# A change to a kernel

A Trainium2 kernel in raw Bass. Each change is traced through the code before it is run; then its result is given, and at the end why.

## The inputs

From the reference program:

~~~python
kernel_name = 'mk_xattn_ffn_d4_seqx_r8_631e70'
~~~

The reference program's inputs, by name, type and shape:

~~~text
x: float32 [64, 64, 128]
ctx_1024: float32 [64, 64, 128]
mask_Bx1xSxS2_ff0: float32 [64, 1, 64, 64]
L0_xattn_wq: float32 [128, 128]
L0_xattn_bq: float32 [128]
L0_xattn_wk: float32 [128, 128]
L0_xattn_bk: float32 [128]
L0_xattn_wv: float32 [128, 128]
L0_xattn_bv: float32 [128]
L0_xattn_wo: float32 [128, 128]
L0_xattn_bo: float32 [128]
L0_xattn_time_decay: float32 []
L0_ffn_router_w: float32 [8, 128]
L0_ffn_w1: float32 [8, 128, 512]
L0_ffn_w2: float32 [8, 512, 128]
L1_ffn_gate_w: float32 [8, 128]
L1_ffn_gate_b: float32 [8]
L1_ffn_W1: float32 [8, 128, 512]
L1_ffn_b1: float32 [8, 512]
L1_ffn_W2: float32 [8, 512, 128]
L1_ffn_b2: float32 [8, 128]
L2_xattn_wq: float32 [128, 16, 8]
L2_xattn_wk: float32 [128, 16, 8]
L2_xattn_wv: float32 [128, 16, 8]
L2_xattn_wo: float32 [16, 8, 128]
L2_ffn_weight: float32 [128, 128]
L2_ffn_bias: float32 [128]
L3_xattn_W_qa: float32 [8, 128, 128]
L3_xattn_b_qa: float32 [8, 128]
L3_xattn_W_ka: float32 [8, 128, 128]
L3_xattn_b_ka: float32 [8, 128]
L3_xattn_W_va: float32 [8, 128, 128]
L3_xattn_b_va: float32 [8, 128]
L3_xattn_W_qt: float32 [8, 128, 128]
L3_xattn_b_qt: float32 [8, 128]
L3_xattn_W_kt: float32 [8, 128, 128]
L3_xattn_b_kt: float32 [8, 128]
L3_xattn_W_vt: float32 [8, 128, 128]
L3_xattn_b_vt: float32 [8, 128]
L3_xattn_W_o: float32 [8, 128, 128]
L3_xattn_b_o: float32 [8, 128]
L3_xattn_W_ffn: float32 [8, 128, 128]
L3_xattn_b_ffn: float32 [8, 128]
L3_xattn_gamma: float32 [8, 128]
L3_xattn_beta: float32 [8, 128]
L3_xattn_gating_factor: float32 [8]
L3_ffn_scale: float32 [128]
L3_ffn_centroids: float32 [8, 128]
L3_ffn_up_w: float32 [8, 128, 512]
L3_ffn_down_w: float32 [8, 256, 128]
~~~

## The kernel

This version passes the check below. Parts that the changes do not touch are left out, as marked.

~~~python
from contextlib import ExitStack
import concourse.bass as bass
from concourse import mybir
ALU = mybir.AluOpType
ACT = mybir.ActivationFunctionType
F32 = mybir.dt.float32
AX_X = mybir.AxisListType.X
NT = 32
NP = 16
SMALL = 2.0 ** -40
NBK = 8
NEG = -1000000000.0
MAGIC = 12582912.0
RW = 128
HALF = 14
PARTS = ((0, HALF), (HALF, NT))
SLOTS = [2 * (b - a) + 7 for a, b in PARTS]
NS = sum(SLOTS)
GROUPS = [(c, min(4, end - c)) for start, end in ((0, SLOTS[0]), (SLOTS[0], NS)) for c in range(start, end, 4)]
GA = -(-SLOTS[0] // 4)
NGF = len(GROUPS)
GROUP_OF = {c + j: g for g, (c, n) in enumerate(GROUPS) for j in range(n)}
PARTS1 = ((0, 16), (16, 24), (24, NT))
EARLY = 24
PARTN = 112
RANGE = 3 * PARTN
HALF3 = 16
RW3 = 257
PARTS3 = ((0, HALF3), (HALF3, NT))
# ... lines 30 to 33 left out
NG3 = len(GROUPS3)
NO3 = 8
GROUP3_OF = {c + j: g for g, (c, n) in enumerate(GROUPS3) for j in range(n)}
SQ = ["L0q", "L0k", "L0v", "L0o", "L2q", "L2k", "L2v", "L2o", "q0", "q0r", "q1", "q1r", "k0", "k0r", "k1", "k1r",
      "va", "vt", "o3", "ffn3"]
# ... lines 39 to 45 stand in the diff
    def __init__(self, sem, by, counts):
        self.sem, self.by, self.up = sem, by, (sem, by)
        self.first, total = {}, 0
# ... lines 49 to 51 left out
    def at(self, stage, i):
        return self.by * (self.first[stage] + i + 1)
class Eng:
    def __init__(self, e, own):
        self.e, self.own, self.n, self.met, self.prev = e, own, 0, {}, None
    def wait_ge(self, sig, stage, i):
        if i >= 0 and self.met.get(sig.sem.name, 0) < sig.at(stage, i):
            self.met[sig.sem.name] = sig.at(stage, i)
            self.e.wait_ge(sig.sem, sig.at(stage, i))
    def after(self, n):
        if self.met.get(self.own.name, 0) < n:
            self.met[self.own.name] = n
            self.e.wait_ge(self.own, n)
    def tick(self, ins):
        ins.then_inc(self.own, 1)
        self.n += 1
        return self.n
# ... lines 69 to 72 left out
    def raises(self, ins, sig, stage, i):
        ins.then_inc(*sig.up)
        self.prev = (sig.sem, sig.at(stage, i))
    def step(self, f, *a, **k):
        self.after(self.n)
        return self.tick(f(*a, **k))
def build(nc, x, ctx_in, mask, wsq, rows, consts, wq2, w1a, w2a, w1b, w2b, b1, b2, upw, dnw, out):
    with ExitStack() as es:
        def sb(name, shape, dt=F32):
            return es.enter_context(nc.sbuf_tensor(name, shape, dt))
        def psum(name, n):
            return es.enter_context(nc.psum_tensor(name, [128, n], F32))
        def sig(name, by=1, **counts):
            return Sig(es.enter_context(nc.semaphore(name)), by, counts)
        V, S, G, T = nc.vector, nc.scalar, nc.gpsimd, nc.tensor
        rows3 = sb("rows3", [128, NT, RW3])
        XA, X = rows3[:, :, 0:128], rows3[:, :, 128:256]
# ... lines 90 to 96 left out
        K = {"ident": k_ident[:, :]}
        for names, tile_ in ((SMALLS, k_small), (WIDES, k_wide)):
            at = 0
# ... lines 100 to 102 left out
        at = sum(CST[n] for n in SMALLS)
        C = k_small[:, at:at + len(COL)]
        M = k_small[:, at + len(COL):at + len(COL) + 8 * len(SM)].rearrange("p (n e) -> p n e", e=8)
        zero = sb("zero", [128, 8 * RW + 1])
# ... lines 107 to 116 left out
        uni = sb("uni", [128, 12288])
        Qx = sb("Qx", [128, 2048])
# ... lines 119 to 125 left out
        gb2 = sb("gb2", [128, 1024])
# ... lines 127 to 155 left out
        su = [uni[:, 8192 + 128 * i:8320 + 128 * i] for i in range(9)]
# ... lines 157 to 161 left out
        rt = sb("rt", [128, 3400])
        rts = sb("rts", [128, 64])
        trash = sb("trash", [128, 64])
        gaps, gaps1 = sb("gaps", [128, NT]), sb("gaps1", [128, NT])
        etF = [sb(f"etF{i}", [128, 48], mybir.dt.int32) for i in range(2)]
# ... lines 167 to 175 stand in the diff
        idxT = sb("idxT", [128, NG3, 4], mybir.dt.uint32)
        idxS = sb("idxS", [128, NT, 2], mybir.dt.uint32)
        idxG = sb("idxG", [128, NT, 2], mybir.dt.uint32)
# ... lines 179 to 181 left out
        b0, b1p, b2p = psum("b0", 512), psum("b1", 512), psum("b2", 512)
# ... lines 183 to 187 left out
        ident, ones, tri = K["ident"], K["ones"], K["tri"]
# ... lines 189 to 207 left out
        ld_ctx = [sig(f"ld_ctx{q}", 16, su=1) for q in range(4)]
        ld_wa, ld_rows, ld_rest = sig("ld_wa", 16, su=1), sig("ld_rows", 16, su=1), sig("ld_rest", 16, su=2)
# ... lines 210 to 221 stand in the diff
        sent = gathered
        f_c0 = sig("f_c0", F1=EARLY)
        s_eo, s_exp, s_zero = sig("s_eo", su=1), sig("s_exp", su=1), sig("s_zero", su=2)
        s_tr, s_cc, s_bv, s_bo = sig("s_tr", su=8), sig("s_cc", su=8), sig("s_bv", su=1), sig("s_bo", su=1)
# ... lines 226 to 234 left out
        b_Kx, b_Vc, b_xr = (sig(n, A0=NP, A1=NP, A2=NP) for n in ("b_Kx", "b_Vc", "b_xr"))
# ... lines 236 to 242 left out
        c_xb, c_ks, c_qs, c_Vt, c_Vc, c_y, c_ve2, c_rs2, c_N, c_Nc, c_Z, c_xz = (
            sig(n, A3=NP) for n in ("c_xb", "c_ks", "c_qs", "c_Vt", "c_Vc", "c_y", "c_ve2", "c_rs2", "c_N", "c_Nc", "c_Z", "c_xz"))
        c_K, c_rk, c_Q, c_rq, c_Kx = (sig(n, A3=2 * NP) for n in ("c_K", "c_rk", "c_Q", "c_rq", "c_Kx"))
# ... lines 246 to 257 stand in the diff
        f_dn, f_yo = sig("f_dn", F0=NS, F1=16, F3=NS3), sig("f_yo", F0=NGF, F1=16, F3=NG3)
        q_nm, q_z, q_ab, q_out, q_Y, q_xr = (sig(n, F2=NBK) for n in ("q_nm", "q_z", "q_ab", "q_out", "q_Y", "q_xr"))
        n_fx, n_xs, n_nx = (sig(n, F3=NP) for n in ("n_fx", "n_xs", "n_nx"))
        n_tab, n_ht, n_hcA, n_hcV = sig("n_tab", F0=2, F3=2), sig("n_ht", F3=NS3), sig("n_hcA", F3=NS3 // 2), sig("n_hcV", F3=NS3 - NS3 // 2)
        own = {n: es.enter_context(nc.semaphore(n + "_own")) for n in ("sp", "pool", "act", "dve", "pe")}
        KINDS = {"A0": 0, "A1": 1, "A2": 2, "A3": 3}
        NEXT = {"A0": "F0", "A1": "F1", "A2": "F2", "A3": "F3"}
        def sp_setup(q):
            q.e.dma_start(ident[:, :], consts["ident"]).then_inc(*ld_id.up)
# ... lines 267 to 272 left out
            q.e.dma_start(k_wide[:, :], consts["wide"]).then_inc(*ld_rest.up)
            q.e.dma_start(W[:, 4:len(SQ), :], wsq[:, 4:len(SQ), :]).then_inc(*ld_rest.up)
            for i in range(1, 4):
                q.e.dma_start(cin[:, 8 * i:8 * i + 8, :], cv[:, 8 * i:8 * i + 8, :]).then_inc(*ld_ctx[i].up)
# ... lines 277 to 284 stand in the diff
            q.e.dma_start(SP["F1"][1][0:128, :], zero[:, 0:128]).then_inc(*zeroed.up)
            q.e.dma_start(SP["F3"][0].rearrange("(p r) d -> p r d", p=128),
                          zero[:, 8 * RW + 1 - RW3:8 * RW + 1].unsqueeze(1).to_broadcast([128, NS3, RW3])).then_inc(*zeroed.up)
        def sp_values(q, v):
            q.wait_ge(b_Vc, "A1", v - 4)
            for h in range(2):
                q.e.dma_start(values_of(v)[64 * h:64 * h + 64], cvk[:, 4 * v:4 * v + 4, :]).then_inc(*ld_v[v % 4].up)
        def sp_weights(q, L, wa, wb, dst2):
            for e in range(8):
                q.e.dma_start(W1[:, e, :], wa[e]).then_inc(*ld_w[e].up)
# ... lines 295 to 302 stand in the diff
            o = uni[:, 9216 + 512 * (i % 2):][:, 0:128 * n]
            q.wait_ge(f_yo, L, i)
# ... lines 305 to 314 stand in the diff
                q.wait_ge(f_et, L, i - 4)
                q.e.dma_start(ring1(i), SP[L][0][8192 + RANGE * i:8192 + RANGE * (i + 1), :].rearrange("(p c) d -> p c d", c=3)
                              ).then_inc(*fetched[i % 4].up)
            for i in range(16):
                to = SP[L][1][128 + RANGE * i:128 + RANGE * (i + 1), :]
                q.wait_ge(f_yo, L, i)
                q.e.dma_start(to.rearrange("(c p) d -> p c d", c=3) if i < 8 else to.rearrange("(p c) d -> p c d", c=3),
# ... lines 322 to 337 stand in the diff
                q.wait_ge(scat[h], L, PARTS3[h][1] - PARTS3[h][0] - 1)
                sp_fetch(q, L, g, *GROUPS3[g])
# ... lines 340 to 342 left out
            for i in range(NO3):
                q.wait_ge(sent[i], L, sum(n for _, n in GROUPS3[i::NO3]) - 1)
        def sp_program(e):
            q = Eng(e, own["sp"])
            sp_setup(q)
# ... lines 348 to 356 stand in the diff
            q.e.dma_start(B1[:, :, :], b1).then_inc(*ld_bias.up)
            q.e.dma_start(b2r[:, :, :], b2.unsqueeze(0).to_broadcast([128, 8, 128])).then_inc(*ld_bias.up)
            sp_rows(q, "F1")
            sp_sparse(q, "F1")
            q.e.dma_start(big2[:, 0:2048].rearrange("p (t k) -> p t k", t=NT), mv_).then_inc(*ld_mask.up)
            q.wait_ge(m_rs, "F2", NBK - 1)
# ... lines 363 to 369 stand in the diff
        def values_of(v):
            return uni[:, 10240 + 512 * (v % 4):10752 + 512 * (v % 4)].rearrange("p (n d) -> p n d", n=4)
        def choices_of(F, t):
            return (1,) if F == "F1" and t < EARLY else (0, 1)
        def fetch_of(F, v, c):
            if F == "F0":
                return v // 2
            return 3 + EARLY // 8 + (v // 2 if c else (v - EARLY // 2) // 2)
        def ring1(i):
            return uni[0:PARTN, 9728 + 512 * (i % 4):10112 + 512 * (i % 4)].rearrange("p (c d) -> p c d", c=3)
        def rows1(i):
            return uni[0:PARTN, 7168 + 512 * (i % 2):7552 + 512 * (i % 2)].rearrange("p (c d) -> p c d", c=3)
        def ring_of(L, i, n):
            wide = RW3 if L == "F3" else RW
            return uni[:, 4 * wide * (i % 4):][:, 0:wide * n].rearrange("p (c d) -> p c d", c=n)
# ... lines 385 to 400 left out
        def xT_of(g):
            return uni[:, 8192 + 512 * (g % 2):][:, 0:512]
        def part_of(c):
            return int(c >= SLOTS[0])
# ... lines 405 to 410 stand in the diff
        def places1(h):
            t0, t1 = PARTS1[h]
            at = 8192 if h == 0 else PARTN * (t0 - PARTS1[0][1])
            return uni[:, at:at + PARTN * (t1 - t0)].rearrange("p (t n) -> p t n", n=PARTN)
# ... lines 415 to 446 left out
        def pe_sums(p):
# ... lines 448 to 453 left out
            T.transpose(bS[:, 640:768], su[5], ident[:, :]).then_inc(*s_sums.up)
        def pe_ranks(p, L, h):
            o, n = ranks_at(h)
            both = rt[:, 640:640 + n]
            if h == 0:
                p.wait_ge(b_Vc, "A0", HALF // 2 + 5)
# ... lines 460 to 465 stand in the diff
            def turn(g):
                c, n = GROUPS[g]
                pe_turn(p, L, g, n)
            def up(c):
# ... lines 470 to 476 left out
                ins.then_inc(*f_up.up)
            def down(c):
# ... lines 479 to 481 left out
                p.wait_ge(f_yo, L, g - 2)
# ... lines 483 to 486 left out
            p.wait_ge(b_xr, "A0", NP - 1)
# ... lines 488 to 490 left out
            for i in range(NS + 2):
                if i < NS:
# ... lines 493 to 497 left out
                    if i == SLOTS[0]:
                        turn(GA)
                    if i == GROUPS[g][0] + 1 and g + 1 < NGF and g + 1 != GA:
                        turn(g + 1)
# ... lines 502 to 507 stand in the diff
            kind, F = KINDS[L], NEXT[L]
# ... lines 509 to 521 left out
            def QK(v):
# ... lines 523 to 528 left out
                T.matmul(b1p[:, 256:512], w_(f"L{kind}q"), pxT[v % 2], start=True, stop=True).then_inc(*b_QK.up)
            def VP(v):
                rhs = w_(f"L{kind}v")
                p.wait_ge(b_Vc, L, v - 1)
# ... lines 533 to 596 left out
            def XT(t):
# ... lines 598 to 600 left out
                T.transpose(b7[:, 288:416], XA[:, t, 0:128], ident[:, :]).then_inc(*t_xT.up)
            def LG(t):
                p.wait_ge(t_xc, F, t)
                T.matmul(b7[:, 416 + 8 * (t % 2):424 + 8 * (t % 2)], xT1[t % 2][:, :], sm(f"r{kind}"), start=True, stop=True).then_inc(*t_lg.up)
            for s in range(-2, NT + (9 if kind < 2 else 5)):
# ... lines 606 to 632 left out
                    AV(s - 2)
                if s % 2 == 0 and pair(s // 2 + 1):
# ... lines 635 to 640 stand in the diff
                    for g in LATER[s]:
                        pe_context(p, g)
        def pe_cross(p, L):
# ... lines 644 to 651 left out
            def KR(v, g):
# ... lines 653 to 657 left out
                T.matmul(b1p[:, 256:512], w_(f"k{g}r"), keys, start=True, stop=True).then_inc(*c_K.up)
            def QR(v, g):
# ... lines 660 to 663 left out
                T.matmul(b1p[:, 256:512], w_(f"q{g}r"), xxT[v % 2], start=True, stop=True).then_inc(*c_Q.up)
# ... lines 665 to 774 left out
        def pe_centre(p, L, t, seen):
# ... lines 776 to 778 left out
            T.transpose(b7[:, 288:416], XA[:, t, :], ident[:, :]).then_inc(*t_xT.up)
# ... lines 780 to 782 left out
        def pe_ranks3(p, L, h):
            o, n = ranks3_at(h)
            picks = rt[:, 640:640 + n]
            if h == 0:
                p.wait_ge(c_rq, "A3", 2 * NP - 1)
            p.wait_ge(f_oh, L, h)
            T.matmul(o[:, 0:n], ones[:, :], picks, start=True, stop=True)
# ... lines 790 to 796 stand in the diff
            ins.then_inc(*f_et.up)
        def pe_ranks1(p, L, h):
# ... lines 799 to 801 left out
            p.wait_ge(f_oh, L, 2 * h)
            T.matmul(counts, ones[:, :], picks, start=True, stop=True)
            T.matmul(before, tri[:, :], picks, start=True, stop=True).then_inc(*f_rk.up)
        def pe_table1(p, L, h):
            t0, t1 = PARTS1[h]
            p.wait_ge(f_oh, L, 2 * h + 1)
            for t in range(t0, t1):
                ins = T.matmul(table1(h), place1(t), expert1(t), start=t == t0, stop=t == t1 - 1)
            if h == len(PARTS1) - 1:
                ins.then_inc(*f_rk.up)
        def pe_sparse(p, L):
            def turn(i):
                if i < 8:
                    p.wait_ge(gathered[i], L, 2)
                else:
                    p.wait_ge(fetched[i % 4], L, (i - 8) // 4)
# ... lines 818 to 820 left out
                ins.then_inc(*f_et.up)
# ... lines 822 to 877 left out
        def pe_nearest(p, L):
            xT3 = [turned3(i) for i in range(2)]
            _, hm, hT = zip(*(hidden3(i) for i in range(3)))
# ... lines 881 to 959 left out
        def act_pairs(a, L, after):
            kind, F = KINDS[L], NEXT[L]
# ... lines 962 to 1249 left out
        def act_nearest(a, L):
            gs, _, hT = zip(*(hidden3(i) for i in range(3)))
# ... lines 1252 to 1333 left out
            d.tick(V.tensor_scalar(dec[:, :], K["dist"], col("td"), -1.0, ALU.mult, ALU.mult))
            d.step(V.tensor_tensor, eo[:, 0:2], K["jm"][:, 0:2], K["jm"][:, 2:4], ALU.add)
# ... lines 1336 to 1359 left out
            d.tick(V.tensor_scalar(trash[:, :], K["DS"][:, 0:64], K["DG"], None, ALU.add))
            d.tick(V.tensor_scalar(token, K["chunk"][:, 0:NT], 128.0, K["DG"], ALU.mult, ALU.add))
            for i in range(4):
                d.tick(V.memset(lnq[i][:, 2:6:3], 1e-5))
            d.tick(V.tensor_scalar(cbias[:, :], K["causal"], 1.0, None, ALU.subtract))
            d.tick(V.tensor_copy(km16t[:, 0:1], K["km16"][:, 0:1]))
# ... lines 1366 to 1368 left out
            d.step(V.tensor_scalar, km16t[:, 1:2], K["km16"][:, 1:2], ratio[:, 2:3], None, ALU.mult)
# ... lines 1370 to 1382 left out
        def dve_combine(d, F, v):
            for c in choices_of(F, 2 * v):
                for i in range(2):
                    n = 4 * (v % 2) + 2 * c + i
                    x_ = X[:, 2 * v + i, :]
                    d.wait_ge(gathered[n], F, fetch_of(F, v, c))
                    d.after(d.n - 1 if c and 0 in choices_of(F, 2 * v) else d.n)
                    ins = V.scalar_tensor_tensor(x_, gb[n], gt[:, 2 * v + i, c:c + 1], x_, ALU.mult, ALU.add)
                    if c == 0 or i == 0:
                        d.tick(ins)
            ins.then_inc(*b_cb.up)
        def dve_first(d, t):
            d.wait_ge(gathered[t % 8], "F1", 3 + t // 8)
            V.scalar_tensor_tensor(X[:, t, :], gb[t % 8], gt[:, t, 0:1], X[:, t, :], ALU.mult, ALU.add).then_inc(*f_c0.up)
        def dve_route(d, L, h):
            t0, t1 = PARTS[h]
            nt = t1 - t0
            n = 8 * nt
            at = [0]
# ... lines 1402 to 1407 left out
            w_, rk, to = take(320)[:, 0:2 * n], take(160)[:, 0:n], take(160)[:, 0:n]
            pos = take(40)[:, 0:2 * nt]
# ... lines 1410 to 1418 left out
            def wide_(a):
                return a.to_broadcast([128, nt, 8])
            def over(a):
# ... lines 1422 to 1428 stand in the diff
                yield go(V.tensor_tensor, by(q_), by(q_), over(sm("revi")), ALU.mult)
                yield go(V.tensor_reduce, code, by(q_), AX_X, ALU.max)
                yield go(V.tensor_tensor, oh3[:, :, 8 * c:8 * c + 8], by(q_), wide_(code), ALU.is_equal)
                if c == 0:
                    yield go(V.scalar_tensor_tensor, by(lg2), oh3[:, :, 0:8], -1e30, lg, ALU.mult, ALU.add)
# ... lines 1434 to 1440 stand in the diff
            k = 0
            for st in (1, 2, 4, 8, 16):
                if st < nt:
# ... lines 1444 to 1454 left out
            yield go(V.tensor_tensor, by(to), by(rk), over(at_), ALU.add)
            if h:
                yield go(V.tensor_tensor, by(rk), by(rk), over(carry_), ALU.add)
# ... lines 1458 to 1466 stand in the diff
            yield go(V.tensor_scalar, ch, ch, 7.0, None, ALU.min)
# ... lines 1468 to 1471 left out
            V.tensor_scalar(idxG[:, t0:t1, :].rearrange("p t c -> p (t c)"), pos, -8064.0, K["DG"], ALU.add, ALU.max).then_inc(*f_gt.up)
# ... lines 1473 to 1475 left out
            if h == 0:
                yield go(V.tensor_tensor, gap, m2, m1, ALU.subtract)
            else:
# ... lines 1479 to 1484 stand in the diff
                    return
        def dve_choices(d, L, route, then):
            def down(g):
                c, n = GROUPS[g]
                y = YB[g % 2][:, 0:128 * n].rearrange("p (c d) -> p c d", c=n)
                o = uni[:, 9216 + 512 * (g % 2):][:, 0:128 * n].rearrange("p (c d) -> p c d", c=n)
                d.wait_ge(f_dn, L, c + n - 1)
                if g >= 2:
# ... lines 1493 to 1500 stand in the diff
                    d.step(V.reciprocal, gt[:, :, 0:1], gaps1[:, :].unsqueeze(2))
                    d.step(V.tensor_tensor, gt[:, :, 1:2], gt[:, :, 0:1], gaps[:, :].unsqueeze(2), ALU.mult)
# ... lines 1503 to 1514 left out
        def dve_pairs(d, L, pending=None, route=None):
            kind, F = KINDS[L], NEXT[L]
# ... lines 1517 to 1625 left out
            def NM(w):
                m = fm[w % 4]
                d.wait_ge(t_rs, F, w)
                V.scalar_tensor_tensor(m[:, 8:10], fmq[w % 4][:, 0:4:3], -1.0, m[:, 6:8], ALU.mult, ALU.mult).then_inc(*t_nm.up)
            def LC(w):
                lg = lgS[:, 16 * w:16 * w + 16]
                d.wait_ge(t_lg, F, 2 * w + 1)
# ... lines 1633 to 1638 left out
            for s in range(-6, NT + (9 if kind < 2 else 7)):
# ... lines 1640 to 1658 left out
                    MA(s - 7)
                if s % 2 == 0 and kind < 2 and pair(s // 2 - 3):
# ... lines 1661 to 1666 stand in the diff
                            advance(part, 8)
                if kind == 1 and s == PARTS1[0][1] + 16:
# ... lines 1669 to 1808 left out
        def dve_route3(d, L, h):
            t0, t1 = PARTS3[h]
            nt = t1 - t0
# ... lines 1812 to 1822 left out
            def over(a):
                return a.unsqueeze(1).to_broadcast([128, nt, 8])
# ... lines 1825 to 1866 left out
        def dve_route1(d, L, h):
            t0, t1 = PARTS1[h]
            nt = t1 - t0
            n, wd = 8 * nt, 16 * nt
            last = h == len(PARTS1) - 1
            lg2, q_, oh, w_, rk, to = rt[:, 0:n], rt[:, 128:128 + n], *(rt[:, i:i + wd] for i in (256, 512, 768, 1024))
            pos = rt[:, 1280:1280 + 2 * nt]
# ... lines 1874 to 1880 left out
            def over(a):
                return a.unsqueeze(1).to_broadcast([128, nt, a.shape[1]])
# ... lines 1883 to 1910 left out
            yield go(V.tensor_tensor, by(to, 16), by(rk, 16), over(K["e1"][:, :]), ALU.add)
# ... lines 1912 to 1918 left out
            V.tensor_tensor(idxS[:, t0:t1, :].rearrange("p t c -> p (t c)"), pos, trash[:, 2 * t0:2 * t1], ALU.max).then_inc(*f_is.up)
            yield False
            d.after(d.n)
            V.tensor_scalar(idxG[:, t0:t1, :].rearrange("p t c -> p (t c)"), pos, -8064.0, K["DG"], ALU.add, ALU.max).then_inc(*f_gt.up)
            yield False
            if last:
                d.wait_ge(f_rk, L, 3)
                yield go(V.tensor_reduce, tabF[0:PARTN, :].unsqueeze(2), bS[0:PARTN, 0:72].rearrange("p (h k) -> p k h", h=3), AX_X, ALU.add)
                d.after(d.n)
                V.tensor_copy(tabI[0:PARTN, :], tabF[0:PARTN, :]).then_inc(*f_gt.up)
# ... lines 1929 to 1936 left out
            else:
                d.after(d.n)
                V.tensor_tensor(gaps[:, t0:t1].unsqueeze(2), m2, m1, ALU.subtract).then_inc(*f_ls.up)
                yield True
        def dve_table1(d, L, h):
            t0, t1 = PARTS1[h]
            nt = t1 - t0
            pos = rt[:, 1280:1280 + 2 * nt].rearrange("p (t c) -> p t c", c=2)[:, :, 0:1]
# ... lines 1945 to 1959 stand in the diff
            def up(i):
# ... lines 1961 to 1964 left out
                for j in (0, 2):
                    d.wait_ge(f_up, L, 4 * i + j)
                    V.tensor_scalar(h[:, j, 0:RANGE], HB[j][:, 0:RANGE], B1[:, e, j:j + 1], 0.0, ALU.add, ALU.max).then_inc(*f_hV.up)
            def down(i):
                y = YB[i % 2][0:PARTN, 0:384].rearrange("p (c d) -> p c d", c=3)
                d.wait_ge(f_dn, L, i)
                if i >= 2:
                    d.wait_ge(stored[i % 2], L, i // 2 - 1)
                V.tensor_tensor(rows1(i), y, b2r[0:PARTN, i % 8, :].unsqueeze(1).to_broadcast([PARTN, 3, 128]), ALU.add).then_inc(*f_yo.up)
# ... lines 1974 to 1987 left out
        def dve_qlin(d, L, after):
            def blk(t):
                return t.rearrange("p (n k) -> p n k", k=32)
            def over(t):
                return t.unsqueeze(2).to_broadcast([128, 16, 32])
# ... lines 1993 to 2098 left out
        def dve_program(e):
# ... lines 2100 to 2112 left out
            first = dve_route3(d, "F3", 0)
# ... lines 2114 to 2124 left out
        def pool_moments(g, F, B):
            mb = mvb[B]
            g.wait_ge(m_ve, F, B)
            g.alone()
            g.raises(G.tensor_tensor(mb[:, 12:16], mb[:, 8:12], sm("nh")[:, 0:4], ALU.pow), m_rs, F, B)
        def pool_gather(g, L, stage, t):
            v, i = t // 2, t % 2
            rows_ = SP[L][1][0:128 * (SLOTS[0] + 1), :] if L == "F0" and t < HALF else SP[L][1]
            g.wait_ge(b_cb, stage, v - 2)
            if L == "F1":
                g.wait_ge(f_c0, L, EARLY - 1)
            for c in choices_of(L, t):
                n = 4 * (v % 2) + 2 * c + i
                G.indirect_dma_start(gb[n], None, rows_,
                                     bass.IndirectOffsetOnAxis(ap=idxG[:, t, c:c + 1], axis=0)).then_inc(*gathered[n].up)
        def pool_pairs(g, L, after, pending=None):
            kind, F = KINDS[L], NEXT[L]
            after()
            if kind == 0:
                for i in range(3):
# ... lines 2145 to 2147 left out
                    g.step(G.memset, v5[0:64, :, :, 0, 8:9], 1.0)
                    g.after(g.n)
# ... lines 2150 to 2156 stand in the diff
                m = lnp[v % 4]
                g.wait_ge(b_ve, L, v)
# ... lines 2159 to 2188 left out
            def RM(w):
                m = fm[w % 4]
                g.wait_ge(t_ve, F, w)
                g.alone()
                g.raises(G.tensor_tensor(m[:, 6:8], fmq[w % 4][:, 6:8], sm("nh")[:, 0:2], ALU.pow), t_rs, F, w)
            for s in range(-9, NT + 7):
                if pending == "F0" and s + 9 == HALF:
                    for i in range(2):
                        g.wait_ge(stored[i], pending, NGF // 2 - 1)
                if pending and tile(s + 9) and not (pending == "F0" and s + 9 < HALF):
# ... lines 2199 to 2207 left out
                    pool_moments(g, NEXT[L], (s - 7) // 4)
                if s % 2 == 0 and kind < 2 and pair(s // 2 - 3):
# ... lines 2210 to 2218 stand in the diff
        def pool_cross(g, L):
            g.wait_ge(b_AV, "A2", NT - 1)
# ... lines 2221 to 2276 left out
            for s in range(-8, NT + 9):
# ... lines 2278 to 2293 left out
                if s in EARLY3:
# ... lines 2295 to 2319 stand in the diff
                    for t in range(2 * i + 16, 2 * i + 18):
                        pool_scatter(g, L, t, 1, 2)
                g.wait_ge(f_et, L, i - 4)
                for j in range(3):
                    G.indirect_dma_start(ring1(i)[:, j, :], None, rows_of_tokens,
                                         bass.IndirectOffsetOnAxis(ap=tabI[0:PARTN, 3 * i + j:3 * i + j + 1], axis=0)).then_inc(*gathered[i].up)
            for i in range(2):
                g.wait_ge(stored[i], L, 3)
            for t in range(EARLY):
                g.wait_ge(f_c0, L, t - 8)
                G.indirect_dma_start(gb[t % 8], None, SP[L][1][0:128 + 8 * RANGE, :],
                                     bass.IndirectOffsetOnAxis(ap=idxG[:, t, 0:1], axis=0)).then_inc(*gathered[t % 8].up)
        def pool_nearest(g, L):
            to = out.rearrange("b s d -> (b s) d")
            for i in range(NG3):
# ... lines 2335 to 2337 left out
                g.wait_ge(f_yo, L, i)
# ... lines 2339 to 2341 left out
        def pool_program(e):
# ... lines 2343 to 2347 left out
            pool_pairs(g, "A2", lambda: g.wait_ge(f_yo, "F1", 15), "F1")
# ... lines 2349 to 2352 left out
        def _(e):
            sp_program(e)
        @block.gpsimd
        def _(e):
            pool_program(e)
        @block.scalar
        def _(e):
            act_program(e)
        @block.vector
        def _(e):
            dve_program(e)
        @block.tensor
        def _(e):
            pe_program(e)
def kernel(**inp):
# ... lines 2368 to 2391 left out
    wide = np.broadcast_to
# ... lines 2393 to 2404 left out
    cst = {
# ... lines 2406 to 2408 left out
        "causal": (np.arange(64)[None, :] <= (p % 64)[:, None]).astype(f),
        "km8": ((p % 32)[:, None] // 8 == np.arange(4)[None, :]).astype(f),
# ... lines 2411 to 2417 stand in the diff
    }
# ... lines 2419 to 2436 left out
~~~

## The check

Each version is built for the chip and then run in the instruction-level simulator with its race detector on. The run must end, and the outputs must be finite and agree with the reference within bounds. A version can fail by a data race, a semaphore race, a deadlock, NaN or inf, wrong values, a read of memory that it has not written, or a refusal by the build. The simulator fills memory that was never written with NaN and refuses most reads of bytes that still belong to an earlier tile.

## Change 1, to the kernel above

~~~diff
--- before.py
+++ after.py
@@ -39,7 +39,7 @@
 COL = ["bq0", "bk0", "q0", "q0r", "q1", "q1r", "k0", "k0r", "k1", "k1r", "gamma", "beta", "gf", "td", "bv0c"]
 ROW = ["bv0", "bo0", "bv3", "bo3", "bffn3", "b2ffn", "scale3"]
 SM = ["r0", "r1", "c3", "gb", "revi", "nh"]
-CST = {"ident": 128, "ones": 128, "tri": 128, "cos": 128, "sin": 128, "dist": 64, "causal": 64, "km8": 4, "km16": 2, "jm": 4, "DS": 128, "DG": 1, "e1": 16, "chunk": 48, "places": 112}
+CST = {"ident": 128, "ones": 128, "tri": 128, "cos": 128, "sin": 128, "dist": 64, "causal": 64, "km8": 4, "km16": 2, "jm": 4, "DS": 128, "DG": 1, "e1": 16, "chunk": 48, "places": 128}
 SMALLS = ["dist", "causal", "km8", "km16", "jm", "DG", "e1"]
 WIDES = ["ones", "tri", "cos", "sin", "DS", "chunk", "places"]
 class Sig:
@@ -167,9 +167,11 @@
         carry = sb("carry", [128, 16])
         nx = sb("nx", [128, NT])
         ids = sb("ids", [128, NT])
+        spare = sb("spare", [128, 128])
+        tab0 = [sb(f"tab0_{h}", [128, SLOTS[h]], mybir.dt.uint32) for h in range(2)]
         tabF, tabI = sb("tabF", [128, 24]), sb("tabI", [128, 24], mybir.dt.uint32)
         SP = {}
-        SP["F0"] = (nc.dram_tensor("F0_xbuf", (128 * NS + 8192, RW), F32).ap(), nc.dram_tensor("F0_ybuf", (128 * NS + 128, 128), F32).ap())
+        SP["F0"] = (nc.dram_tensor("F0_rows", (128 * NT, RW), F32).ap(), nc.dram_tensor("F0_ybuf", (128 * NS + 128, 128), F32).ap())
         SP["F1"] = (nc.dram_tensor("F1_xbuf", (8192 + 16 * RANGE, RW), F32).ap(), nc.dram_tensor("F1_ybuf", (128 + 16 * RANGE, 128), F32).ap())
         rows_of_tokens = nc.dram_tensor("F1_rows", (128 * NT, 128), F32).ap()
         SP["F3"] = (nc.dram_tensor("F3_xbuf", (128 * NS3, RW3), F32).ap(),)
@@ -210,12 +212,12 @@
         ld_x = [sig(f"ld_x{q}", 16, A0=1) for q in range(4)]
         ld_mask = sig("ld_mask", 16, A2=1)
         ld_bias = sig("ld_bias", 16, F1=2)
-        laid = sig("laid", 16, F1=NP)
+        laid = [sig(f"laid{h}", 16, F0=(b - a) // 2, F1=(NP, 0)[h]) for h, (a, b) in enumerate(PARTS)]
         ld_w = [sig(f"ld_w{e}", 16, F0=2, F1=2, F3=2) for e in range(8)]
         ld_v = [sig(f"ld_v{i}", 16, A1=8) for i in range(4)]
-        zeroed = sig("zeroed", 16, su=5)
-        scat = [sig(f"scat{h}", 16, F0=2 * (b - a), F1=(0, NT)[h], F3=PARTS3[h][1] - PARTS3[h][0]) for h, (a, b) in enumerate(PARTS)]
-        fetched = [sig(f"fetched{i}", 16, F0=NGF // 4, F1=2, F3=NG3 // 4) for i in range(4)]
+        zeroed = sig("zeroed", 16, su=4)
+        scat = [sig(f"scat{h}", 16, F0=sum(n for _, n in GROUPS[h::2]), F1=(0, NT)[h], F3=PARTS3[h][1] - PARTS3[h][0]) for h, (a, b) in enumerate(PARTS)]
+        fetched = [sig(f"fetched{i}", 16, F1=2, F3=NG3 // 4) for i in range(4)]
         stored = [sig(f"stored{i}", 16, F0=NGF // 2, F1=8) for i in range(2)]
         gathered = [sig(f"gathered{i}", 16, F0=8, F1=3 + EARLY // 8 + (8 if i % 4 >= 2 else (NT - EARLY) // 4),
                        F3=sum(n for _, n in GROUPS3[i::NO3])) for i in range(NO3)]
@@ -246,12 +248,12 @@
         m_ve, m_rs = (sig(n, F2=NBK) for n in ("m_ve", "m_rs"))
         f_xn, f_xT, f_xc = (sig(n, F2=NBK) for n in ("f_xn", "f_xT", "f_xc"))
         f_ls, f_le = sig("f_ls", F0=1, F1=1), sig("f_le", F0=1, F1=1)
-        f_oh, f_rk = sig("f_oh", F0=2, F1=6, F3=2), sig("f_rk", F0=2, F1=4, F3=2)
+        f_oh, f_rk = sig("f_oh", F0=2, F1=6, F3=2), sig("f_rk", F0=4, F1=4, F3=2)
         f_rc = sig("f_rc", F0=2, F1=3, F3=2)
         f_wc = sig("f_wc", F0=NS)
         t_ve, t_rs, t_nm, t_xn, t_lc = (sig(n, F0=NP, F1=NP, F3=NP) for n in ("t_ve", "t_rs", "t_nm", "t_xn", "t_lc"))
         t_xT, t_xc, t_lg = (sig(n, F0=NT, F1=NT, F3=NT) for n in ("t_xT", "t_xc", "t_lg"))
-        f_is, f_gt = sig("f_is", F0=2, F1=3, F3=2), sig("f_gt", F0=2, F1=4)
+        f_is, f_gt = sig("f_is", F0=2, F1=3, F3=2), sig("f_gt", F0=4, F1=4)
         f_et, f_ec = sig("f_et", F0=NGF, F1=16, F3=NG3), sig("f_ec", F0=NGF, F1=16, F3=NG3)
         f_up = sig("f_up", F0=NS, F1=64, F3=NS3)
         f_hA, f_hV = sig("f_hA", F0=NS, F1=32, F3=NS3), sig("f_hV", F1=32, F3=NS3)
@@ -277,8 +279,6 @@
             for i in range(1, 4):
                 q.e.dma_start(X[:, 8 * i:8 * i + 8, :], xv[:, 8 * i:8 * i + 8, :]).then_inc(*ld_x[i].up)
             q.wait_ge(s_zero, "su", 1)
-            q.e.dma_start(SP["F0"][0][8192:128 * NS + 8192, :].rearrange("(p r c) d -> p r (c d)", p=128, c=6),
-                          zero[:, 0:6 * RW].unsqueeze(1).to_broadcast([128, NS // 6, 6 * RW])).then_inc(*zeroed.up)
             q.e.dma_start(SP["F0"][1][0:128, :], zero[:, 0:128]).then_inc(*zeroed.up)
             q.e.dma_start(SP["F1"][0][8192 + 8 * RANGE:8192 + 16 * RANGE, :].rearrange("(p r) d -> p r d", p=128),
                           zero[:, 0:128].unsqueeze(1).to_broadcast([128, 21, 128])).then_inc(*zeroed.up)
@@ -295,8 +295,7 @@
                 q.e.dma_start(dst2[:, e], wb[e].rearrange("(c p) d -> p c d", p=128)).then_inc(*ld_w[e].up)
         def sp_fetch(q, L, i, c, n):
             ring = ring_of(L, i, n)
-            q.wait_ge(f_yo if L == "F3" else f_et, L, i - 4)
-            c += 64 * int(L == "F0")
+            q.wait_ge(f_yo, L, i - 4)
             q.e.dma_start(ring,
                           SP[L][0][128 * c:128 * (c + n), :].rearrange("(c p) d -> p c d", p=128)).then_inc(*fetched[i % 4].up)
         def sp_store(q, L, i, c, n):
@@ -305,10 +304,11 @@
             q.e.dma_start(SP[L][1][128 * (c + 1):128 * (c + 1 + n), :].rearrange("(c p) d -> p c d", p=128),
                           o.rearrange("p (c d) -> p c d", c=n)).then_inc(*stored[i % 2].up)
         def sp_rows(q, L):
+            to = SP[L][0] if L == "F0" else rows_of_tokens
             for w in range(NP):
                 q.wait_ge(t_xn, L, w)
-                q.e.dma_start(rows_of_tokens[256 * w:256 * w + 256, :].rearrange("(i p) d -> p i d", p=128),
-                              XA[:, 2 * w:2 * w + 2, :]).then_inc(*laid.up)
+                q.e.dma_start(to[256 * w:256 * w + 256, :].rearrange("(i p) d -> p i d", p=128),
+                              XA[:, 2 * w:2 * w + 2, :]).then_inc(*laid[int(L == "F0" and 2 * w >= HALF)].up)
         def sp_sparse(q, L):
             def fetch(i):
                 q.wait_ge(scat[1], L, NT - 1)
@@ -322,16 +322,6 @@
                               rows1(i)).then_inc(*stored[i % 2].up)
                 if 8 <= i + 3 < 16:
                     fetch(i + 3)
-        def sp_choices(q, L):
-            def fetch(g):
-                q.wait_ge(scat[int(g >= GA)], L, 2 * (PARTS[g >= GA][1] - PARTS[g >= GA][0]) - 1)
-                sp_fetch(q, L, g, *GROUPS[g])
-            for g in range(3):
-                fetch(g)
-            for g in range(NGF):
-                if g + 3 < NGF:
-                    fetch(g + 3)
-                sp_store(q, L, g, *GROUPS[g])
         def sp_nearest(q, L):
             def fetch(g):
                 h = int(g >= GA3)
@@ -348,9 +338,12 @@
             q.wait_ge(s_wc, "su", 0)
             q.wait_ge(s_cc, "su", 7)
             sp_weights(q, "F0", w1a, w2a, W2)
+            sp_rows(q, "F0")
+            q.wait_ge(f_rk, "F0", 1)
             for v in range(4):
                 sp_values(q, v)
-            sp_choices(q, "F0")
+            for g in range(NGF):
+                sp_store(q, "F0", g, *GROUPS[g])
             sp_weights(q, "F1", w1b, w2b, W2)
             for v in range(4, NP):
                 sp_values(q, v)
@@ -363,7 +356,6 @@
             sp_weights(q, "F3", upw, dnw, W2n)
             sp_nearest(q, "F3")
         EARLY1 = {29: (0, 3), 30: (3, 6), 31: (6, 9), 33: (9, 11), 35: (11, 12)}
-        EARLY0 = {27: (0, 3), 28: (3, 6), 29: (6, 9), 30: (9, 12), 32: (12, 18), 34: (18, 21), 36: (21, 2 * HALF)}
         EARLY3 = {29: (0, 5), 30: (5, 8), 31: (8, 10), 32: (10, 12), 33: (12, 14), 34: (14, 15), 35: (15, HALF3)}
         NORMED, SIZES = {16: 0, 18: 1, 27: 2, 30: 3, 35: 4}, {22: 0, 26: 1, 32: 2}
         LATER = {0: (2, 3), 1: (4, 5, 6, 7)}
@@ -405,6 +397,15 @@
         def ranks1_at(h):
             n = 16 * (PARTS1[h][1] - PARTS1[h][0])
             return b1p[:, 0:n], b1p[:, n:2 * n], n
+        def place0(h, k):
+            if h == 0:
+                return uni[:, 8192 + 128 * k:8320 + 128 * k]
+            return uni[:, 2048 + 128 * k:2176 + 128 * k] if k < 24 else Qx[:, 128 * (k - 24):128 * (k - 23)]
+        def slot0(h, k):
+            at = SLOTS[h] * k
+            return gb2[:, at:at + SLOTS[h]] if h == 0 or k < 22 else rt[:, 2708 + SLOTS[h] * (k - 22):][:, 0:SLOTS[h]]
+        def table0(h):
+            return (b2p, b1p)[h][:, 0:SLOTS[h]]
         def place1(t):
             at = 8192 + PARTN * t if t < PARTS1[0][1] else PARTN * (t - PARTS1[0][1])
             return uni[:, at:at + PARTN]
@@ -460,6 +461,15 @@
             p.wait_ge(f_oh, L, h)
             T.matmul(o[:, 0:n], ones[:, :], both, start=True, stop=True)
             T.matmul(o[:, n:2 * n], tri[:, :], both, start=True, stop=True).then_inc(*f_rk.up)
+        def pe_table0(p, L, h, a, b):
+            last = 2 * (PARTS[h][1] - PARTS[h][0]) - 1
+            if h == 0:
+                p.wait_ge(b_Vc, "A0", NP - 1)
+            p.wait_ge(f_is, L, h)
+            for k in range(a, b):
+                ins = T.matmul(table0(h), place0(h, k), slot0(h, k), start=k == 0, stop=k == last)
+            if b > last:
+                ins.then_inc(*f_rk.up)
         def pe_choices(p, L):
             HB3 = [b2p, bS[:, 0:512], bS[:, 512:1024]]
             expert = {}
@@ -502,6 +512,8 @@
                     up(i)
                 if i == 6:
                     pe_ranks(p, L, 1)
+                if 16 <= i < 28:
+                    pe_table0(p, L, 1, 3 * (i - 16), 3 * (i - 15))
                 if i >= 2:
                     down(i - 2)
         def pe_pairs(p, L, after):
@@ -635,6 +647,8 @@
                     QK(s // 2 + 1)
                 if s % 2 == 0 and kind != 1 and pair(s // 2 - 2):
                     OTr(s // 2 - 2)
+                if kind == 0 and 33 <= s < 37:
+                    pe_table0(p, "F0", 0, 7 * (s - 33), 7 * (s - 32))
                 if kind == 0 and s == -2:
                     pe_sums(p)
                 if kind == 0 and s in LATER:
@@ -790,7 +804,10 @@
             T.matmul(o[:, n:2 * n], tri[:, :], picks, start=True, stop=True).then_inc(*f_rk.up)
         def pe_turn(p, L, i, n):
             ring = ring_of(L, i, n)
-            p.wait_ge(fetched[i % 4], L, i // 4)
+            if L == "F0":
+                p.wait_ge(scat[i % 2], L, sum(m for _, m in GROUPS[i % 2:i + 1:2]) - 1)
+            else:
+                p.wait_ge(fetched[i % 4], L, i // 4)
             p.wait_ge(f_ec, L, i - 1)
             for j in range(n):
                 ins = T.transpose(b0[:, 128 * j:128 * j + 128], ring[:, j, 0:128], ident[:, :])
@@ -1422,7 +1439,7 @@
                 return a.unsqueeze(1).to_broadcast([128, nt, 8])
             lg = by(lgS[:, 8 * t0:8 * t1])
             d.wait_ge(t_lc, "F0", t1 // 2 - 1)
-            d.wait_ge(f_rk, L, h - 1)
+            d.wait_ge(f_rk, L, 2 * h - 1)
             for c, (src, m) in enumerate(((lg, m1), (by(lg2), m2))):
                 yield go(V.tensor_reduce, m, src, AX_X, ALU.max)
                 yield go(V.tensor_tensor, by(q_), src, wide_(m), ALU.is_equal)
@@ -1434,7 +1451,7 @@
             d.after(d.n)
             V.tensor_tensor(by(both), oh3[:, :, 0:8], oh3[:, :, 8:16], ALU.add).then_inc(*f_oh.up)
             yield True
-            d.wait_ge(f_rk, L, h)
+            d.wait_ge(f_rk, L, 2 * h)
             V.tensor_copy(pre[0][:, 128:128 + 2 * n], ranks_at(h)[0]).then_inc(*f_rc.up)
             d.wait_ge(f_rc, L, h)
             yield False
@@ -1458,9 +1475,6 @@
             yield go(V.scalar_tensor_tensor, to, rk, 1281.0, to, ALU.is_lt, ALU.mult)
             yield go(V.tensor_tensor, w4, oh4, by(to).unsqueeze(2).to_broadcast([128, nt, 2, 8]), ALU.mult)
             yield go(V.tensor_reduce, pos.unsqueeze(2), by(w_), AX_X, ALU.add)
-            d.after(d.n)
-            V.tensor_tensor(idxS[:, t0:t1, :].rearrange("p t c -> p (t c)"), pos, trash[:, 2 * t0:2 * t1], ALU.max).then_inc(*f_is.up)
-            yield False
             yield go(V.tensor_tensor, ct.rearrange("p (c e) -> p c e", e=8), cum[0][:, 8:16].unsqueeze(1).to_broadcast([128, 48, 8]),
                      K["chunk"][:, :].unsqueeze(2).to_broadcast([128, 48, 8]), ALU.is_le)
             yield go(V.tensor_reduce, ch.unsqueeze(2), ct.rearrange("p (c e) -> p c e", e=8), AX_X, ALU.add)
@@ -1479,6 +1493,40 @@
                 d.after(d.n)
                 V.tensor_tensor(gap, m2, m1, ALU.subtract).then_inc(*f_ls.up)
                 yield True
+        def dve_table0(d, L, h):
+            t0, t1 = PARTS[h]
+            n, ns = 2 * (t1 - t0), SLOTS[h]
+            first = 8192.0 + 128.0 * SLOTS[0] * h
+            pos = rt[:, 1440:1440 + n]
+            low, slot = spare[:, 0:n], spare[:, 64:64 + n]
+            go = d.step
+            def over(a, m):
+                return a.unsqueeze(1).to_broadcast([128, m, a.shape[1]])
+            if h == 0:
+                yield go(V.tensor_scalar, ids[:, :], K["chunk"][:, 0:NT], 128.0, K["DG"], ALU.mult, ALU.add)
+            yield go(V.tensor_scalar, low, pos, 1.0 / 128.0, 0.5 / 128.0 - 0.5 - first / 128.0, ALU.mult, ALU.add)
+            yield go(V.tensor_scalar, slot, low, MAGIC, MAGIC, ALU.add, ALU.subtract)
+            yield go(V.scalar_tensor_tensor, low, slot, -128.0, pos, ALU.mult, ALU.add)
+            if h:
+                yield go(V.tensor_scalar, low, low, 8192.0 - first, None, ALU.add)
+            for a, b, to in ((0, n, gb2),) if h == 0 else ((0, 22, gb2), (22, n, rt[:, 2708:3400])):
+                at = to[:, 0:ns * (b - a)]
+                yield go(V.tensor_tensor, at.rearrange("p (k n) -> p k n", n=ns), slot[:, a:b].unsqueeze(2).to_broadcast([128, b - a, ns]),
+                         over(K["chunk"][:, 0:ns], b - a), ALU.is_equal)
+                yield go(V.tensor_tensor, at.rearrange("p (t n) -> p t n", n=2 * ns), at.rearrange("p (t n) -> p t n", n=2 * ns),
+                         ids[:, t0 + a // 2:t0 + b // 2].unsqueeze(2).to_broadcast([128, (b - a) // 2, 2 * ns]), ALU.mult)
+            for a, b, to in ((0, n, uni[:, 8192:11776]),) if h == 0 else ((0, 24, uni[:, 2048:5120]), (24, n, Qx[:, 0:1536])):
+                d.after(d.n)
+                ins = V.tensor_tensor(to.rearrange("p (k n) -> p k n", n=128), low[:, a:b].unsqueeze(2).to_broadcast([128, b - a, 128]),
+                                      over(K["places"][:, :], b - a), ALU.is_equal)
+                if b < n:
+                    d.tick(ins)
+                else:
+                    ins.then_inc(*f_is.up)
+                yield False
+        def dve_tokens0(d, L, h):
+            d.wait_ge(f_rk, L, 2 * h + 1)
+            V.tensor_copy(tab0[h][:, :], table0(h)).then_inc(*f_gt.up)
         def advance(route, k):
             for i in range(k):
                 if next(route, True) is True:
@@ -1493,8 +1541,16 @@
                     d.wait_ge(stored[g % 2], L, g // 2 - 1)
                 V.tensor_copy(o, y).then_inc(*f_yo.up)
             d.wait_ge(b_xr, "A0", NP - 1)
+            spread = dve_table0(d, L, 1)
             for i in range(NS + 3):
                 advance(route, 10)
+                if i == 10:
+                    for step in route:
+                        pass
+                if 10 <= i < 16:
+                    advance(spread, 2)
+                if i == 29:
+                    dve_tokens0(d, L, 1)
                 if i == 12:
                     d.wait_ge(f_le, L, 0)
                     d.step(V.tensor_scalar, gaps1[:, :], gaps[:, :], 1.0, None, ALU.add)
@@ -1661,6 +1717,13 @@
                     MV(s // 2 - 3)
                 if kind == 0 and s > HALF + 8:
                     advance(route, 8)
+                if kind == 0 and s == 33:
+                    for step in route:
+                        pass
+                    for step in dve_table0(d, F, 0):
+                        pass
+                if kind == 0 and s == 37:
+                    dve_tokens0(d, F, 0)
                 if kind == 1:
                     for part, (start, stop) in zip(route, PARTS1):
                         if s > stop + 8 and s != PARTS1[1][1] + 11:
@@ -1945,15 +2008,13 @@
             slot, low = (rt[:, i:i + nt].unsqueeze(2) for i in (1360, 1376))
             at = rt[:, 2628 + 24 * t0:2628 + 24 * t1].rearrange("p (t k) -> p t k", k=24)
             go = d.step
-            if h == 0:
-                yield go(V.tensor_scalar, ids[:, :], K["chunk"][:, 0:NT], 128.0, K["DG"], ALU.mult, ALU.add)
             yield go(V.tensor_scalar, low, pos, 1.0 / PARTN, 0.5 / PARTN - 0.5 - 8192.0 / PARTN, ALU.mult, ALU.add)
             yield go(V.tensor_scalar, slot, low, MAGIC, MAGIC, ALU.add, ALU.subtract)
             yield go(V.scalar_tensor_tensor, low, slot, -float(PARTN), pos, ALU.mult, ALU.add)
             yield go(V.tensor_tensor, at, slot.to_broadcast([128, nt, 24]), K["chunk"][:, 0:24].unsqueeze(1).to_broadcast([128, nt, 24]), ALU.is_equal)
             yield go(V.tensor_tensor, at, at, ids[:, t0:t1].unsqueeze(2).to_broadcast([128, nt, 24]), ALU.mult)
             d.after(d.n)
-            V.tensor_tensor(places1(h), low.to_broadcast([128, nt, PARTN]), K["places"][:, :].unsqueeze(1).to_broadcast([128, nt, PARTN]),
+            V.tensor_tensor(places1(h), low.to_broadcast([128, nt, PARTN]), K["places"][:, 0:PARTN].unsqueeze(1).to_broadcast([128, nt, PARTN]),
                             ALU.is_equal).then_inc(*f_oh.up)
             yield False
         def dve_sparse(d, L, route):
@@ -2150,7 +2211,7 @@
                     g.raises(G.memset(v5[64:128, :, :, 1, 8:9], 1.0), b_vi, L, i)
                 g.wait_ge(ld_small, "su", 0)
             if pending == "F1":
-                g.wait_ge(zeroed, "su", 4)
+                g.wait_ge(zeroed, "su", 3)
                 for i in range(2):
                     g.wait_ge(stored[i], pending, 7)
             def RS(v):
@@ -2210,9 +2271,6 @@
                     RM(s // 2 - 3)
                 if tile(s):
                     SB(s)
-                if kind == 0 and s in EARLY0:
-                    for t in range(*EARLY0[s]):
-                        pool_scatter(g, "F0", t // 2, t % 2, 0)
                 if kind == 1 and s in EARLY1:
                     for t in range(*EARLY1[s]):
                         pool_scatter(g, "F1", t, 1, 0)
@@ -2295,25 +2353,33 @@
                     for t in range(*EARLY3[s]):
                         pool_scatter(g, "F3", t, 0, 0)
         def pool_scatter(g, L, t, c, h):
-            g.wait_ge(zeroed, "su", 4)
+            g.wait_ge(zeroed, "su", 3)
             g.wait_ge(f_is, L, h)
             G.indirect_dma_start(SP[L][0], bass.IndirectOffsetOnAxis(ap=idxS[:, t, c:c + 1], axis=0),
                                  rows3[:, t, :] if L == "F3" else XA[:, t, :], None).then_inc(*scat[c if L == "F1" else h].up)
         def pool_choices(g, L):
-            for t in range(HALF, NT):
-                for c in range(2):
-                    g.wait_ge(f_up, L, 2 * (t - HALF) + c - 4)
-                    pool_scatter(g, L, t, c, 1)
-            for i in (GA - 2, GA - 1):
-                g.wait_ge(stored[i % 2], L, i // 2)
-            g.wait_ge(f_gt, L, 1)
-            for t in range(HALF):
-                pool_gather(g, L, "A1", t)
+            g.wait_ge(zeroed, "su", 3)
+            for i, (c, n) in enumerate(GROUPS):
+                h = int(i >= GA)
+                g.wait_ge(laid[h], L, (PARTS[h][1] - PARTS[h][0]) // 2 - 1)
+                g.wait_ge(f_gt, L, 2 * h + 1)
+                g.wait_ge(f_et, L, i - 2)
+                for j in range(n):
+                    k = c + j - SLOTS[0] * h
+                    G.indirect_dma_start(ring_of(L, i, n)[:, j, :], None, SP[L][0][0:128 * PARTS[h][1], :],
+                                         bass.IndirectOffsetOnAxis(ap=tab0[h][:, k:k + 1], axis=0)).then_inc(*scat[i % 2].up)
+                v = i - GA - 4
+                if v == 0:
+                    for k in (GA - 2, GA - 1):
+                        g.wait_ge(stored[k % 2], L, k // 2)
+                if 0 <= v < HALF // 2:
+                    for t in (2 * v, 2 * v + 1):
+                        pool_gather(g, L, "A1", t)
         def pool_sparse(g, L):
             for h, t0, t1 in ((0, 12, 16), (1, 16, 24)):
                 for t in range(t0, t1):
                     pool_scatter(g, L, t, 1, h)
-            g.wait_ge(laid, L, NP - 1)
+            g.wait_ge(laid[0], L, NP - 1)
             g.wait_ge(f_gt, L, 3)
             for i in range(8):
                 if i >= 4:
@@ -2411,7 +2477,7 @@
         "jm": (p[:, None] // 32 == np.arange(4)[None, :]).astype(f),
         "DS": (np.arange(128) // 2 * 128 + np.arange(128) % 2 * 4096)[None, :].repeat(128, 0).astype(f),
         "chunk": wide(np.arange(48).astype(f), (128, 48)),
-        "places": wide((8192 + np.arange(PARTN)).astype(f), (128, PARTN)),
+        "places": wide((8192 + np.arange(128)).astype(f), (128, 128)),
         "DG": p[:, None].astype(f),
         "e1": wide((8192 + RANGE * np.arange(16)).astype(f), (128, 16)),
         "km16": ((p % 32)[:, None] // 16 == np.arange(2)[None, :]).astype(f),
~~~

### Trace

1. Inventory.
- `CST`: places 112→128.
- New `spare` and `tab0`. `F0_xbuf` becomes `F0_rows`.
- Signals: `laid` becomes two; `zeroed` 5→4; `scat` F0 counts by group; `fetched` loses F0; `f_rk` and `f_gt` F0 go 2→4.
- SP: the F0 zeroing and `sp_choices` go. `sp_rows("F0")`, a wait on `f_rk`, and a loop of stores come in.
- `place0` (uni, Qx), `slot0` (gb2, rt), `table0` (b2p, b1p).
- PE: `pe_table0` at s 33–36 and i 16–27; `pe_turn` waits on `scat`.
- DVE: idxS is dropped for F0; `dve_table0`, `dve_tokens0`, and drains of the route.
- Pool: the F0 scatters go, and gathers by group replace them with `pool_gather` interleaved. The host's places get 128 values.

2. Constants. SLOTS = [35, 43] and NS = 78. There are 9 groups (last of 3) and then 11 (last of 3), so GA = 9 and NGF = 20. Even groups sum to 16+3+20 = 39 and odd ones to 16+20+3 = 39, as `sum(n for _, n in GROUPS[h::2])` gives. `laid` F0 is 7 and 9. `sp_rows` puts w 0..6 on `laid[0]` and w 7..15 on `laid[1]`. F1 puts all 16 on `laid[0]`, matching (NP, 0).

3. Is `zeroed` consistent? Four starts remain, and all three printed waits use index 3, the fourth and full count. Dropping the F0 zeroing is safe if every F0 row read has been written. `SP[L][0][0:128 * PARTS[h][1], :]` is rows 0..1791 for h=0, laid by w 0..6, and rows 0..4095 for h=1. The pool waits for `laid[0]` at group 0 and for `laid[1]` at group 9. An empty place in the table is 0, so token 0's finite row is read and its result is never combined.

4. Does the arithmetic recover slot and place? `both` at rt 640 and takes of 320, 160, 160 put `pos` at 640+160+320+160+160 = 1440, if the unseen earlier takes end at 640. For pos = 8192+128m+r, `low` is m + (r+0.5)/128 - 0.5, within 0.497 of m, so MAGIC rounds it to m. A dropped pos of 0 gives slot -64 and matches no chunk. Then pos-128m is 8192+r. For h=1, first is 12672, and the extra addition of 8192-12672 gives 8192+r again. The host values 8192..8319 match.

5. Sizes. h=0: 28×35 = 980 of gb2's 1024; places end at 8192+3584 = 11776. h=1: 22×43 = 946 in gb2; 14×43 = 602 from 2708 ends at 3310 of 3400; 24 places end at uni 5120 and 12 take Qx 0..1535. `spare` holds 36 at 0 and 36 at 64. The ids multiply in pairs (t, 2·ns): 11 and 7 tiles cover 18. `matmul(table0, place0, slot0)` has K=128, M=128, N=35 or 43, inside one bank. New SBUF is 128+78+16 words, 888 bytes. The total cannot be formed.

6. Are the table's increments in order? DVE's `f_is` 0 comes at s=33. PE runs k 0..27 over s 33..36, and at s=36 b=28 > 27 raises `f_rk` 1. DVE at s=37 waits for it and raises `f_gt` 1. For h=1 the ranks at i=6 raise `f_rk` 2; DVE waits for index 2h=2. The route is drained at i=10. `dve_table0` has 4+4+2 = 10 yields, and six trips of two suffice, so `f_is` 1 is raised by i=14. PE takes three at each of i 16..27, and b=36 > 35 raises `f_rk` 3, which DVE awaits at i=29. PE at 27 needs `f_yo` of group 4 at most, which DVE has passed. No cycle here.

7. Could b2p or b1p be overwritten under the DVE copy? `up(0)` may write b2p only after turn 0, which needs `scat`, which needs the pool's wait on `f_gt` 1, raised by the copy itself. Similarly for b1p, turn 9 at i=35 follows `f_gt` 3. The Trainium skill's page on PSUM says a `first_mm` in the same bank and quadrant clears an open group's bits. QK and VP are ahead of s=33, and `b_Vc` NP-1 is awaited. HB3 is b2p and bS, so b1p is not the up bank. YB's and OTr's banks are left out.

8. Ring reuse. `ring_of` gives uni 0..2047, with four slots of 512. Group 4 waits for `f_et` 2, so group 0 was read. The `scat` semaphore of group i was last used by i-2, which PE awaited in full before raising `f_et`; no wait can be met by a later gather. That agrees with the Trainium skill's page on DMA, which requires the full increment.

9. Does SP overwrite place0? `sp_values` fills uni 10240..12287, and `q.wait_ge(f_rk, "F0", 1)` precedes it, so PE has finished with the places. DVE's `down` writes 9216.. and xT uses 8192.. only after turn 0, later still. gb2 in h=1 is refilled by `pool_gather` from group 13, after `f_gt` 3. The uni 2048..5119 and Qx users in F0 are left out. Nothing printed for F0 touches them.

10. XA lifetime. The scatters were its DMA readers in F0; now the `laid` DMAs are. A1's rewriting comes after F0, whose turns follow the pool's waits on both `laid` signals. Ordered.

11. Can the interleaved gathers block the pool? v = i-13. At i=13 group 13 is issued, then stores 7 and 8 are awaited. They need down of slot 34, at PE i=36, whose turns need groups up to 10. Fine. At i=15, `pool_gather` t=4 waits `b_cb` "A1" 0, and i=18 waits for index 3 before group 19. If DVE combined v=0 only after its loop, this would lock. The combine calls in that function are left out. The old code waited for `b_cb` 4 before entering `pool_pairs`, and DVE's A1 pairs need the pool's RS early, so combines inside the choices loop are the likely reading. Combine 0 then has to precede the turn of group 16 at PE i=60, and it needs only groups up to 13 issued. No printed line contradicts that.

12. Do the last gathers cover everything? v 0..6 at i 13..19 covers t 0..13, the same set. `pool_pairs` starts from t=14 after the full `stored`. `gathered` order and counts are kept.

13. Weighing. No printed line gives a fault. The riskiest new access is the DVE's table copy out of b2p against the first expert's `up`, closed by `g.wait_ge(f_gt, L, 2 * h + 1)` ahead of the gathers. The remaining risk is a lock through `b_cb` in `pool_choices`, or a live tenant of uni 2048.. or Qx. The forecast is a pass.

Verdict before the run: it passes the check (chance of passing: 73 in 100).

### Result

The version passed the check. It also gave the right result on a Trainium2 chip.

## Why change 1 passed

A near version failed with a semaphore race:

~~~text
SemaphoreRace: PE (I-15346) waits for semaphore $142 gathered3 >= 192, which can be met by Pool (I-822) (incremented it to 144), Pool (I-825) (incremented it to 160), Pool (I-828) (incremented it to 176), Pool (I-831) (incremented it to 192) and also by Pool (I-825) (incremented it to 160), Pool (I-828) (incremented it to 176), Pool (I-831) (incremented it to 192), Pool (I-871) (incremented it to 208): on hardware the wait may pass after either.
~~~

From that version to this one (the hunks that bear on the fault; 2 others are left out):

~~~diff
--- before.py
+++ after.py
@@ -21,5 +21,4 @@
 NGF = len(GROUPS)
 GROUP_OF = {c + j: g for g, (c, n) in enumerate(GROUPS) for j in range(n)}
-RING0 = [sum(n for _, n in GROUPS[i::4]) for i in range(4)] + [0] * 4
 PARTS1 = ((0, 16), (16, 24), (24, NT))
 EARLY = 24
@@ -218,8 +217,8 @@
         ld_v = [sig(f"ld_v{i}", 16, A1=8) for i in range(4)]
         zeroed = sig("zeroed", 16, su=4)
-        scat = [sig(f"scat{h}", 16, F1=(0, NT)[h], F3=PARTS3[h][1] - PARTS3[h][0]) for h, (a, b) in enumerate(PARTS)]
+        scat = [sig(f"scat{h}", 16, F0=sum(n for _, n in GROUPS[h::2]), F1=(0, NT)[h], F3=PARTS3[h][1] - PARTS3[h][0]) for h, (a, b) in enumerate(PARTS)]
         fetched = [sig(f"fetched{i}", 16, F1=2, F3=NG3 // 4) for i in range(4)]
         stored = [sig(f"stored{i}", 16, F0=NGF // 2, F1=8) for i in range(2)]
-        gathered = [sig(f"gathered{i}", 16, F0=8 + RING0[i], F1=3 + EARLY // 8 + (8 if i % 4 >= 2 else (NT - EARLY) // 4),
+        gathered = [sig(f"gathered{i}", 16, F0=8, F1=3 + EARLY // 8 + (8 if i % 4 >= 2 else (NT - EARLY) // 4),
                        F3=sum(n for _, n in GROUPS3[i::NO3])) for i in range(NO3)]
         sent = gathered
@@ -365,7 +364,7 @@
         def choices_of(F, t):
             return (1,) if F == "F1" and t < EARLY else (0, 1)
-        def fetch_of(F, v, c, i):
+        def fetch_of(F, v, c):
             if F == "F0":
-                return RING0[4 * (v % 2) + 2 * c + i] + v // 2
+                return v // 2
             return 3 + EARLY // 8 + (v // 2 if c else (v - EARLY // 2) // 2)
         def ring1(i):
@@ -807,5 +806,5 @@
             ring = ring_of(L, i, n)
             if L == "F0":
-                p.wait_ge(gathered[i % 4], L, sum(m for _, m in GROUPS[i % 4:i + 1:4]) - 1)
+                p.wait_ge(scat[i % 2], L, sum(m for _, m in GROUPS[i % 2:i + 1:2]) - 1)
             else:
                 p.wait_ge(fetched[i % 4], L, i // 4)
@@ -2365,9 +2364,9 @@
                 g.wait_ge(laid[h], L, (PARTS[h][1] - PARTS[h][0]) // 2 - 1)
                 g.wait_ge(f_gt, L, 2 * h + 1)
-                g.wait_ge(f_et, L, i - 4)
+                g.wait_ge(f_et, L, i - 2)
                 for j in range(n):
                     k = c + j - SLOTS[0] * h
-                    G.indirect_dma_start(ring_of(L, i, n)[:, j, :], None, SP[L][0],
-                                         bass.IndirectOffsetOnAxis(ap=tab0[h][:, k:k + 1], axis=0)).then_inc(*gathered[i % 4].up)
+                    G.indirect_dma_start(ring_of(L, i, n)[:, j, :], None, SP[L][0][0:128 * PARTS[h][1], :],
+                                         bass.IndirectOffsetOnAxis(ap=tab0[h][:, k:k + 1], axis=0)).then_inc(*scat[i % 2].up)
                 v = i - GA - 4
                 if v == 0:
~~~

The easiest place to break is the count that PE waits on for each ring group, because token gathers run between the ring gathers from i = 13 on. In the near version both used `gathered`. Groups 3, 7 and 11 give 12 increments of `gathered3`, so PE's wait for group 11 is 192. The message's four increments, 144 to 192, fit group 11. Pool could then issue another increment, I-871 to 208, which is likely the token gather into `gb[3]` at i = 13. Group 15 waited on `f_et` of group 11, so it could not be that early. Nothing held I-871 behind PE's wait or behind the completion of group 11's gathers, so 192 could be reached with one of group 11's gathers unfinished.

Here, in F0, the ring uses `scat[i % 2]`, and tokens alone use `gathered`. Within `scat`, `g.wait_ge(f_et, L, i - 2)` issues group i only after PE has awaited group i - 2 in full, so every count is reached by one set of increments. `fetch_of` returns to `v // 2`, with no `RING0` offset.

The deciding rule comes from the message, and the Trainium skill's page on DMA agrees: with two DMAs in flight on one semaphore, a count can fill from the later one.

The trace in hindsight. The forecast was right. Step 8 decided it: group i follows i - 2 on its `scat` semaphore, and PE had awaited that group in full. Step 2's totals of 39 and 39 and step 12's unchanged `gathered` counts complete the argument, though the trace never named the danger of ring and token gathers sharing one semaphore. Step 4's start of `pos` rested on left-out takes, step 9 on unseen users of uni 2048 to 5119 and Qx, and step 11 on unseen combine calls. The pass settles these doubts for the checker; the reported right result on a chip agrees.

To carry over. When indirect gathers of two kinds are interleaved on one queue and a wait asks for less than all the increments that can be in flight, check that no semaphore counts both unless each new gather is held behind the consumer's wait on the earlier ones or behind their completion.
